# Vision transformer block with patch embedding, attention and top-two expert feed-forward

A Trainium2 kernel in raw Bass, and a series of changes to it. Each change is traced through the code, then its result is given.

The kernel handles 16 images as eight pairs of 98 tokens: patch convolution, layer norm, 12-head attention and output projection, then a second norm and top-2 routing to eight experts. Each of the five engines runs its own program, and named semaphores order the engines' sharing of SBUF buffers and of the eight banks of `ps`. The first four pairs are embedded ahead of a step loop, in which attention, projection and routing for different pairs overlap; the q, k and v weights are split into high and low parts from `raw`. Routed rows are scattered to `slots` in DRAM, reloaded per expert, and sent through the gate, up and down matmuls. Most expert halves are scattered to `parts` and added back from there, while the halves in `ONCHIP` are added through membership matmuls in `combine`.

## The inputs

The reference program's inputs, by name, type and shape:

~~~text
x: float32 [16, 3, 112, 112]
L0_tok_conv_w: float32 [192, 3, 16, 16]
L0_tok_conv_b: float32 [192]
L0_tok_pos_table: float32 [1024, 192]
L0_attn_W_Q: float32 [12, 192, 64]
L0_attn_b_Q: float32 [12, 64]
L0_attn_W_K: float32 [12, 192, 64]
L0_attn_b_K: float32 [12, 64]
L0_attn_W_V: float32 [12, 192, 64]
L0_attn_b_V: float32 [12, 64]
L0_attn_W_O: float32 [12, 64, 192]
L0_attn_b_O: float32 [192]
L0_ffn_gate_w: float32 [8, 192]
L0_ffn_w13: float32 [8, 1024, 192]
L0_ffn_w2: float32 [8, 192, 512]
L0_ffn_norm_w: float32 [8, 192]
~~~

## The kernel

This version passes the check below. Parts that the changes do not touch are left out, as marked.

~~~python
from contextlib import ExitStack
import numpy as np
import concourse.bass as bass
from concourse import mybir
IMAGES, CHANNELS, SIDE, PATCH = 16, 3, 112, 16
PER_SIDE = SIDE // PATCH
TOK = PER_SIDE * PER_SIDE
D = 192
DA, DR = 128, 64
HEADS, DH = 12, 64
QKV = HEADS * DH
HP = HEADS // 2
EXPERTS, TOPK, HID = 8, 2, 512
N = IMAGES * TOK
CAP = -(-5 * TOPK * N // (4 * EXPERTS))
GRID = 32
PT = 2 * TOK
PAIRS = IMAGES // 2
PH = 4
SLOT = 64
EVEN = TOK + 1
KC = CHANNELS * PATCH * PATCH // 128
STRIDE = 256
EROWS = (CAP + 1) // 2
EC = 2 * EROWS
JT = HID // 128
XW = D + 4
LAID = 112
ONCHIP = ((EXPERTS - 2, 0), (EXPERTS - 2, 1), (EXPERTS - 1, 0), (EXPERTS - 1, 1))
PARTS = 2
QUARTERS = 4
FAR = float(1 << 20)
LN_EPS, RMS_EPS = 1e-5, 1e-6
RMS_GAIN, RMS_BIAS = 1.0 + RMS_EPS / 4, LN_EPS * RMS_EPS / 4
IGNORE = -100000.0
def vit_block(nc, patches, conv_w, w_qkv, w_o, w13, w2, by_column, by_row, before, masking, blank, zeros, numbers, out):
    f32, f32r, bf16, u32 = mybir.dt.float32, mybir.dt.float32r, mybir.dt.bfloat16, mybir.dt.uint32
    ALU, ACT, AX = mybir.AluOpType, mybir.ActivationFunctionType, mybir.AxisListType
    slots = nc.dram_tensor("slots", [EXPERTS * STRIDE, XW], f32, kind="Internal").ap()
    parts = nc.dram_tensor("parts", [TOPK * N + EXPERTS * STRIDE, D], f32, kind="Internal").ap()
    with ExitStack() as ctx:
        def sb(name, shape, dt=f32):
            return ctx.enter_context(nc.sbuf_tensor(name, shape, dt))
        def sem(name):
            return ctx.enter_context(nc.semaphore(name))
# ... lines 46 to 65 left out
        xp = sb("xp", [128, PH, KC, PT])
        h = sb("h", [PT, PAIRS, D])
        y = sb("y", [PT, 2, D])
        yA = sb("yA", [128, 2, PH, 128], f32r)
        yR = sb("yR", [128, PH, 128], f32r)
        qT = sb("qT", [128, HP, PH, 2, SLOT])
        kT = sb("kT", [128, HP, PH, 2, TOK])
        v = sb("v", [128, PH, QKV])
        stats = sb("stats", [PT, 2, 6])
        mv = sb("mv", [PT, 2, 2])
        ve = sb("ve", [PT, 2])
        rstd = sb("rstd", [PT, 2])
        sm = sb("sm", [128, 2, HEADS, TOK])
        prob = sb("prob", [128, 2, HEADS, SLOT])
        smax = sb("smax", [128, HEADS])
        ssum = sb("ssum", [128, 2, HEADS])
        srec = sb("srec", [128, 2, HEADS])
        probT = sb("probT", [128, HP, 2, TOK])
        zs = sb("zs", [128, 2, HP, PT])
        bvx = sb("bvx", [128, HP, PT])
        h2 = sb("h2", [PT, PH, D])
# ... lines 87 to 112 left out
        RAW = 2 * W13 + 2
# ... lines 114 to 131 left out
        ps = ctx.enter_context(nc.psum_tensor("ps", [128, 8, 512], f32))
# ... lines 133 to 156 left out
        zehi_ready, zelo_ready, sg_ready, hT_ready = (sem(x) for x in ("zehi_ready", "zelo_ready", "sg_ready", "hT_ready"))
        ehi_ready, elo_ready, toke_ready, ye_ready = (sem(x) for x in ("ehi_ready", "elo_ready", "toke_ready", "ye_ready"))
        sent = [[sem(f"sent{j}{r}") for r in range(2)] for j in range(2)]
        ld_numbers = sem("ld_numbers")
        ld_part = [[sem(f"ld_part{k}{b}") for b in range(PARTS)] for k in range(TOPK)]
        member_ready, yohi_ready, yolo_ready, combined = (sem(x) for x in ("member_ready", "yohi_ready", "yolo_ready", "combined"))
        out_ready, stored = sem("out_ready"), sem("stored")
        CA = KC // 2
        FIRST, LAST = range(PH), range(PH, PAIRS)
        block = ctx.enter_context(nc.Block())
        def conv_bank(p):
            return PH + p if p < PH else 6
        def yt_bank(p):
            return p if p < PH else 7 if p < PAIRS - 2 else p % 2
        STEPS = range(-2, PAIRS + 3)
        def in_pairs(p):
            return 0 <= p < PAIRS
        def embedded(s):
            return (s + PH + 2,) if -2 <= s < 2 else ()
        def quarter(t, b):
            n = PAIRS // QUARTERS
            return t[b * n * PT:(b + 1) * n * PT, :].rearrange("(p q) d -> q p d", q=PT)
        def quarter_of(t, b):
            n = PAIRS // QUARTERS
            return t[:, b * n:(b + 1) * n, :]
        def all_sent(engine):
            for j in range(2):
                for r in range(2):
                    engine.wait_ge(sent[j][r], 16 * (EXPERTS // 2 - 1))
        def load_part(engine, k, b):
            n = PAIRS // PARTS
            rows_ = parts[k * N + b * n * PT:k * N + (b + 1) * n * PT, :]
            engine.dma_start(part[:, k, b * n:(b + 1) * n, :], rows_.rearrange("(p q) d -> q p d", q=PT)).then_inc(ld_part[k][b], 16)
        @block.sync
        def _(sp):
            def load_w13(e, j):
                sp.dma_start(raw13[j], w13[e]).then_inc(ld_w[j], 16)
            def load_w2(e, j):
                sp.dma_start(w2s[:, j], w2[e]).then_inc(ld_d[j], 16)
            def load_slots(e, j):
                sp.dma_start(xe[:, j], slots[bass.ds(e * STRIDE, STRIDE), :].rearrange("(p two) d -> p two d", two=2)).then_inc(ld_e[j], 16)
            sp.dma_start(convw[:, 0:CA], conv_w[:, 0:CA]).then_inc(ld_conv[0], 16)
            sp.dma_start(xp[:, 0], patches[0]).then_inc(ld_x[0], 16)
            sp.dma_start(convw[:, CA:KC], conv_w[:, CA:KC]).then_inc(ld_conv[1], 16)
            for p in FIRST[1:]:
                sp.dma_start(xp[:, p], patches[p]).then_inc(ld_x[p], 16)
            for w in range(3):
                sp.dma_start(raw[:, w * 2 * QKV:(w + 1) * 2 * QKV], w_qkv[w]).then_inc(ld_qkv[w], 16)
            for p in FIRST:
                sp.wait_ge(conv_done, p + 1)
                sp.dma_start(xp[:, p], patches[PH + p]).then_inc(ld_x[p], 16)
            sp.dma_start(wo[:], w_o).then_inc(ld_wo, 16)
            for e in range(EXPERTS):
                sp.dma_start(slots[e * STRIDE:(e + 1) * STRIDE, :], blank[e * STRIDE:(e + 1) * STRIDE, :]).then_inc(zeroed, 16)
            sp.dma_start(parts[0:TOPK * N, :].rearrange("(q n) d -> q (n d)", q=LAID), zeros).then_inc(zeroed, 16)
            sp.wait_ge(wlo_ready, 3)
            for j in range(2):
                load_w13(j, j)
            sp.wait_ge(conv_done, PAIRS)
            for j in range(2):
                load_w2(j, j)
            sp.dma_start(tokens_row[:], numbers).then_inc(ld_numbers, 16)
            for a in range(2):
                for k in range(TOPK):
                    sp.wait_ge(scattered[a][k], 16 * PAIRS // 2)
            load_slots(0, 0)
            load_slots(1, 1)
            for e in range(EXPERTS - 2):
                j = e % 2
                sp.wait_ge(elo_ready, e + 1)
                sp.wait_ge(zelo_ready, e + 1)
                load_w13(e + 2, j)
                sp.wait_ge(et_done, e + 1)
                sp.wait_ge(toke_ready, e + 1)
                load_slots(e + 2, j)
                if e >= 1:
                    sp.wait_ge(down_done, 2 * e)
                    load_w2(e + 1, 1 - j)
            sp.wait_ge(down_done, 2 * (EXPERTS - 2))
            load_w2(EXPERTS - 1, 1)
            all_sent(sp)
            for b in range(PARTS):
                for k in range(TOPK):
                    load_part(sp, k, b)
            for b in range(QUARTERS):
                sp.wait_ge(out_ready, b + 1)
                sp.dma_start(quarter(out, b), quarter_of(base, b)).then_inc(stored, 16)
            sp.wait_ge(stored, 16 * QUARTERS)
        @block.tensor
        def _(pe):
            mm = nc.tensor.matmul
            def conv(p):
                pe.wait_ge(ld_x[p % PH], 16 * (1 + p // PH))
                if p >= PH:
                    pe.wait_ge(h_ready, p)
                if p == PAIRS - 1:
                    pe.wait_ge(h2T_ready, 1)
                for c in range(KC):
                    if p == 0 and c % CA == 0:
                        pe.wait_ge(ld_conv[c // CA], 16)
                    last = mm(ps[0:PT, conv_bank(p), 0:D], xp[:, p % PH, c, :], convw[:, c, :], start=(c == 0), stop=(c == KC - 1))
                last.then_inc(conv_done, 1)
            def transpose_y(p):
                bank = yt_bank(p)
                pe.wait_ge(y_ready, p + 1)
                if p == PH:
                    pe.wait_ge(h_ready, PH)
                    pe.wait_ge(bo_ready, 1)
                elif p == PH + 1:
                    pe.wait_ge(ylo_ready, p)
                elif p > PH:
                    pe.wait_ge(sm_ready, PH)
                nc.tensor.transpose(ps[:, bank, 0:PT], y[:, p % 2, 0:DA], ident[0:PT, 0:PT])
                nc.tensor.transpose(ps[0:DR, bank, 128:128 + PT], y[:, p % 2, DA:D], ident[0:PT, 0:PT]).then_inc(yt_done, 1)
# ... lines 271 to 282 left out
                    mm(o, yR[:, q, :], wqkv[:, 2, 0, 1, c], start=False, stop=False)
                    last = mm(o, yR[:, q, :], wqkv[:, 2, 1, 1, c], start=False, stop=True)
                last.then_inc(v_done, 1)
            def queries_keys(half):
                pe.wait_ge(ylo_ready, PH * (half + 1))
                for n in range(2 * HP):
                    w, hp = n // HP, n % HP
                    if half and n == 2:
                        pe.wait_ge(z_ready, PH - 1)
                    if not half and hp == 0:
                        pe.wait_ge(wlo_ready, w + 1)
                    if n >= 4:
                        if n - 4 < HP:
                            pe.wait_ge(q_ready, HP * half + n - 3)
                        else:
                            pe.wait_ge(k_ready, HP * half + n - 3 - HP)
                    c = slice(128 * hp, 128 * (hp + 1))
                    o = ps[:, (0, 1, 4, 5)[n % 4], 0:2 * PH * EVEN].rearrange("p (s t) -> p s t", t=EVEN)
                    def tokens(t):
                        return t.rearrange("p a (i s) -> p (a i) s", i=2)[:, :, 0:EVEN]
                    mm(o, wqkv[:, w, 0, 0, c], tokens(yA[:, 0]), start=True, stop=False)
                    mm(o, wqkv[:, w, 0, 0, c], tokens(yA[:, 1]), start=False, stop=False)
                    mm(o, wqkv[:, w, 1, 0, c], tokens(yA[:, 0]), start=False, stop=False)
                    mm(o, wqkv[:, w, 0, 1, c], tokens(yR[:]), start=False, stop=False)
                    mm(o, wqkv[:, w, 1, 1, c], tokens(yR[:]), start=False, stop=True).then_inc(qk_done, 1)
# ... lines 308 to 330 left out
            def outputs(p):
# ... lines 332 to 334 left out
                for hp in range(HP):
                    for i in range(2):
                        r = slice(SLOT * i, SLOT * (i + 1))
                        for a in range(2):
                            hd = 2 * hp + a
                            last = mm(ps[DH * a:DH * (a + 1), 4 + i, hp * TOK:(hp + 1) * TOK], v[r, p % PH, DH * hd:DH * (hd + 1)], probT[r, hp, a, :],
                                      start=True, stop=True)
                last.then_inc(z_done, 1)
            def project(p):
                pe.wait_ge(z_ready, p + 1)
                if p >= 1:
                    pe.wait_ge(h2T_ready, p)
                pe.wait_ge(h_ready, PAIRS - 1 if p == 0 else PAIRS)
                for c in range(HP):
                    last = mm(ps[0:PT, 6, 0:D], zs[:, p % 2, c, :], wo[:, c, :], start=(c == 0), stop=(c == HP - 1))
                last.then_inc(wo_done, 1)
            def transpose_h2(p):
                pe.wait_ge(h2_ready, p + 1)
                for c in range(2):
                    last = nc.tensor.transpose(ps[0:D // 2, 6, 256 + c * PT:256 + (c + 1) * PT], h2[:, p % PH, c * D // 2:(c + 1) * D // 2], ident[0:PT, 0:PT])
                last.then_inc(h2t_done, 1)
            def logits(p):
                pe.wait_ge(h2T_ready, p + 1)
                if p >= 1:
                    pe.wait_ge(before_read, p)
                else:
                    pe.wait_ge(ylo_ready, PH + 2)
                for c in range(2):
                    last = mm(ps[0:PT, 7, 256:256 + EXPERTS], h2T[:, c, :], gatec[:, c, :], start=(c == 0), stop=(c == 1))
                last.then_inc(lg_done, 1)
            def count_before(p):
                pe.wait_ge(both_ready, p + 1)
                if p >= 1:
                    pe.wait_ge(seen_ready, p)
                mm(ps[0:PT, 7, 264:264 + EXPERTS], earlier[:], both[:, p % 2, :], start=True, stop=False)
                mm(ps[0:PT, 7, 264:264 + EXPERTS], ones[:], seen[:], start=False, stop=True).then_inc(before_done, 1)
            def bias_values():
                pe.wait_ge(ld_wo, 16)
                pe.wait_ge(bvx_ready, 1)
                pe.wait_ge(h_ready, PH)
                for c in range(HP):
                    mm(ps[0:PT, 7, 0:D], bvx[:, c, :], wo[:, c, :], start=(c == 0), stop=(c == HP - 1))
                for c in range(2):
                    last = mm(ps[0:D // 2, 7, 256:256 + EXPERTS], mean[:], gatew[:, c, :], start=(c == 0), stop=(c == 1))
                last.then_inc(bo_done, 1)
            def keep_busy(n, bank):
                for _ in range(n):
                    mm(ps[:, bank, :], filler[:, 0:128], filler[:], start=True, stop=True)
            pe.wait_ge(filler_ready, 1)
            keep_busy(8, 0)
            for p in FIRST:
                conv(p)
                if p == PH - 2:
                    pe.wait_ge(ld_columns, 16)
                    transpose_y(0)
            for p in FIRST[1:-1]:
                transpose_y(p)
            keep_busy(8, conv_bank(0))
            transpose_y(PH - 1)
            keep_busy(6, conv_bank(0))
            pe.wait_ge(all_zeroed, 1)
            queries_keys(0)
            pe.wait_ge(ld_before, 16)
            pe.wait_ge(ld_masks, 16)
            for s in STEPS:
                if in_pairs(s):
                    transpose_p(s)
                if in_pairs(s + 2) and s != PH - 2:
                    scores(s + 2)
                if s in (0, 1, 2):
# ... lines 405 to 430 left out
            def transpose_x(e, j):
                for r in range(2):
                    c = r * EROWS
                    nc.tensor.transpose(ps[:, j, c:c + EROWS], xe[0:EROWS, j, r, 0:DA], ident[0:EROWS, 0:EROWS])
                    last = nc.tensor.transpose(ps[0:DR, j, EC + c:EC + c + EROWS], xe[0:EROWS, j, r, DA:D], ident[0:EROWS, 0:EROWS])
                last.then_inc(et_done, 1)
            def gate_up(e):
                j = e % 2
                pe.wait_ge(zehi_ready, e + 1)
                pe.wait_ge(elo_ready, e + 1)
                for jt in range(JT):
                    if e >= 1:
                        pe.wait_ge(hT_ready, JT * (e - 1) + jt + 1)
                    for u in range(2):
                        o = ps[:, 2 + jt, u * EC:(u + 1) * EC]
                        w = slice(u * HID + 128 * jt, u * HID + 128 * (jt + 1))
                        mm(o, wsp[:, j, 0, 0, w], zeA[:, j, 0, :], start=True, stop=False)
                        mm(o, wsp[:, j, 1, 0, w], zeA[:, j, 0, :], start=False, stop=False)
                        if jt == 0 and u == 0:
                            pe.wait_ge(zelo_ready, e + 1)
                        mm(o, wsp[:, j, 0, 0, w], zeA[:, j, 1, :], start=False, stop=False)
                        mm(o, wsp[:, j, 0, 1, w], zeR[:, j, :], start=False, stop=False)
                        last = mm(o, wsp[:, j, 1, 1, w], zeR[:, j, :], start=False, stop=True)
                    last.then_inc(gu_done, 1)
            def down(e):
                j = e % 2
                pe.wait_ge(hT_ready, JT * (e + 1))
                pe.wait_ge(ld_d[j], 16 * (e // 2 + 1))
                for r in range(2):
                    if (e - 1, r) in ONCHIP:
                        pe.wait_ge(yolo_ready, ONCHIP.index((e - 1, r)) + 1)
                    elif e >= 1:
                        pe.wait_ge(ye_ready, 2 * (e - 1) + r + 1)
                    for jt in range(JT):
                        last = mm(ps[0:EROWS, 6 + r, 0:D], hT[:, j, jt, r * EROWS:(r + 1) * EROWS], w2s[:, j, jt, :],
                                  start=(jt == 0), stop=(jt == JT - 1))
                    last.then_inc(down_done, 1)
# ... lines 468 to 470 left out
            keep_busy(4, 2)
            def combine(i):
                pe.wait_ge(member_ready, i + 1)
                pe.wait_ge(yolo_ready, i + 1)
                if i == 0:
                    pe.wait_ge(zelo_ready, EXPERTS)
                    pe.wait_ge(hT_ready, JT * (EXPERTS - 1) + 2)
                for p in range(PAIRS):
                    o = ps[0:PT, p // 2, (p % 2) * D:(p % 2 + 1) * D]
                    mm(o, member[:, i, p * PT:(p + 1) * PT], yo[:, i, 0, :], start=(i == 0 and p % 2 == 0), stop=False)
                    last = mm(o, member[:, i, p * PT:(p + 1) * PT], yo[:, i, 1, :], start=False, stop=(i == len(ONCHIP) - 1 and p % 2 == 1))
                    if i == len(ONCHIP) - 1 and p % 2:
                        last.then_inc(combined, 1)
            gate_up(0)
            for e in range(EXPERTS - 2):
                gate_up(e + 1)
                pe.wait_ge(ld_e[e % 2], 16 * (e // 2 + 2))
                pe.wait_ge(zelo_ready, e + 1)
                transpose_x(e + 2, e % 2)
                down(e)
            down(EXPERTS - 2)
            gate_up(EXPERTS - 1)
            for i in range(2):
                combine(i)
            down(EXPERTS - 1)
            for i in range(2, len(ONCHIP)):
                combine(i)
        @block.scalar
        def _(act):
            A = nc.scalar.activation
            act.dma_start(columns[:], by_column).then_inc(ld_columns, 16)
            act.dma_start(rowwise[:], by_row).then_inc(ld_rowwise, 16)
            act.dma_start(earlier[:], before).then_inc(ld_before, 16)
            act.dma_start(masks[:], masking).then_inc(ld_masks, 16)
            def y_hi(p):
                act.wait_ge(yt_done, p + 1)
                q, bank = p % PH, yt_bank(p)
                A(yA[:, 0, q, :].rearrange("q (i s) -> q i s", i=2)[:, :, 0:TOK], ps[:, bank, 0:PT].rearrange("q (i t) -> q i t", i=2), ACT.Copy)
                A(yR[0:DR, q, :].rearrange("q (i s) -> q i s", i=2)[:, :, 0:TOK], ps[0:DR, bank, 128:128 + PT].rearrange("q (i t) -> q i t", i=2),
                  ACT.Copy).then_inc(yhi_ready, 1)
            def queries_keys(half, some):
                for n in some:
                    w, hp = n // HP, n % HP
                    act.wait_ge(qk_done, 2 * HP * half + n + 1)
                    o = ps[:, (0, 1, 4, 5)[n % 4], 0:2 * PH * EVEN].rearrange("p (s t) -> p s t", t=EVEN)
                    if not w:
                        A(qT[:, hp].rearrange("q a i s -> q (a i) s")[:, :, 0:TOK], o[:, :, 0:TOK], ACT.Identity,
                          bias=bq[:, hp:hp + 1]).then_inc(q_ready, 1)
            def split_qkv(w):
                act.wait_ge(ld_qkv[w], 16)
                A(wqkv[:, w, 0].rearrange("q c n -> q (c n)"), raw[:, 2 * QKV * w:2 * QKV * (w + 1)], ACT.Copy).then_inc(whi_ready, 1)
            def diagonal(p):
                act.wait_ge(pt_done, p + 1)
                if p >= 1:
                    act.wait_ge(z_done, p)
                A(probT[:].rearrange("k (b h) a t -> k b (h a) t", b=2), ps[:, 2:4, 0:384].rearrange("k b (h q) -> k b h q", q=SLOT)[:, :, :, 0:TOK],
                  ACT.Copy).then_inc(pt_ready, 1)
            def weigh_second(p):
                act.wait_ge(gap_ready, p + 1)
                if p >= 2:
                    act.wait_ge(bscale_ready, p - 1)
                act.wait_ge(scale2_ready, p + 1)
                A(ratio[:, p % 2:p % 2 + 1], gap[:, p % 2:p % 2 + 1], ACT.Exp, scale=scale2[:, p % PH, 0:1]).then_inc(ratio_ready, 1)
            def exponentials(p):
                act.wait_ge(sm_ready, p + 1)
                if p >= 2:
                    act.wait_ge(pt_done, p - 1)
                A(prob[:, p % 2, :, 0:TOK], sm[:, p % 2], ACT.Exp, scale=DH ** -0.5).then_inc(exp_ready, 1)
            def values(p):
                act.wait_ge(v_done, p + 1)
                A(v[:, p % PH, :].rearrange("r (j n) -> r j n", j=2), ps[:, 2:4, 0:384], ACT.Copy).then_inc(v_ready, 1)
            def outputs(p):
                act.wait_ge(z_done, p + 1)
                if p >= 2:
                    act.wait_ge(wo_done, p - 1)
                A(zs[:, p % 2].rearrange("q h (i t) -> q i h t", i=2), ps[:, 4:6, 0:HP * TOK].rearrange("q i (h t) -> q i h t", t=TOK), ACT.Copy).then_inc(z_ready, 1)
# ... lines 547 to 556 left out
            def transposed_h2(p):
                act.wait_ge(h2t_done, p + 1)
                if p >= 1:
                    act.wait_ge(lg_done, p)
                A(h2T[:], ps[0:D // 2, 6, 256:256 + 2 * PT].rearrange("q (c t) -> q c t", c=2), ACT.Copy).then_inc(h2T_ready, 1)
            def bases_of(p):
                act.wait_ge(bscale_ready, p + 1)
                A(base[:, p, :], h2[:, p % PH, :], ACT.Identity, scale=bscale[:, p % PH, 0:1], bias=bscale[:, p % PH, 1:2]).then_inc(base_ready, 1)
            def split_hi(e, c):
                j = e % 2
                if c == 0:
                    act.wait_ge(ld_w[j], 16 * (e // 2 + 1))
                A(wsp[:, j, 0, c, :], raw13[j][:, c * W13:(c + 1) * W13], ACT.Copy).then_inc(ehi_ready, 1)
# ... lines 570 to 611 left out
            def x_hi(e):
                j = e % 2
                act.wait_ge(et_done, e + 1)
                A(zeA[:, j, 0, :], ps[:, j, 0:EC], ACT.Copy, scale=raw13[j][:, 2 * W13:2 * W13 + 1])
                A(zeR[0:DR, j, :], ps[0:DR, j, EC:2 * EC], ACT.Copy, scale=raw13[j][0:DR, 2 * W13 + 1:2 * W13 + 2]).then_inc(zehi_ready, 1)
            def silu(e, jt):
                act.wait_ge(gu_done, JT * e + jt + 1)
                if e >= 1:
                    act.wait_ge(hT_ready, JT * (e - 1) + jt + 1)
                A(sg[:, jt, :], ps[:, 2 + jt, 0:EC], ACT.Silu).then_inc(sg_ready, 1)
            def weigh(e):
                j = e % 2
                act.wait_ge(toke_ready, e + 1)
                for r in range(2):
                    act.wait_ge(down_done, 2 * e + r + 1)
                    if (e, r) in ONCHIP:
                        A(yo[:, ONCHIP.index((e, r)), 0, :], ps[0:EROWS, 6 + r, 0:D], ACT.Copy, scale=cwe[:, e, r:r + 1]).then_inc(yohi_ready, 1)
                        continue
                    if e >= 2:
                        act.wait_ge(sent[j][r], 16 * (e // 2))
                    A(ye[0:EROWS, j, r, :], ps[0:EROWS, 6 + r, 0:D], ACT.Copy, scale=cwe[:, e, r:r + 1]).then_inc(ye_ready, 1)
            for e in range(2):
# ... lines 634 to 638 left out
                    silu(e + 1, jt)
                    if jt < 2:
                        split_hi(e + 2, jt)
                x_hi(e + 2)
                weigh(e)
            weigh(EXPERTS - 2)
            for jt in range(JT):
                silu(EXPERTS - 1, jt)
            weigh(EXPERTS - 1)
        @block.gpsimd
        def _(pool):
            P = nc.gpsimd
            P.memset(filler[:], 0.0).then_inc(filler_ready, 1)
            P.memset(mhalf[:], -0.5)
            P.memset(yA[:].bitcast(f32), 0.0)
            P.memset(yR[:].bitcast(f32), 0.0).then_inc(y_zeroed, 1)
            P.memset(qT[:], 0.0)
            P.memset(prob[:], 0.0)
            P.memset(row[:], 0.0)
# ... lines 658 to 660 left out
            pool.wait_ge(all_zeroed, 1)
            n = 0
            def power(out_, tmp, in_, scale, eps):
                nonlocal n
                P.tensor_scalar(tmp, in_, scale, eps, ALU.mult, ALU.add).then_inc(pool_seq, 1)
                n += 1
                pool.wait_ge(pool_seq, n)
                return P.tensor_tensor(out_, tmp, mhalf[:, 0:1], ALU.pow)
            def norm(p):
                a = slice(p % 2, p % 2 + 1)
                pool.wait_ge(mv_ready, p + 1)
                power(rstd[:, a], ve[:, a], mv[:, p % 2, 1:2], 1.0, LN_EPS).then_inc(rstd_ready, 1)
            def scales2(p):
                nonlocal n
                a, q = p % 2, p % PH
                pool.wait_ge(mv2_ready, p + 1)
                P.tensor_scalar(ve2[:, a, 0:1], mv2[:, a, 1:2], 1.0, LN_EPS, ALU.mult, ALU.add).then_inc(pool_seq, 1)
                P.tensor_scalar(ve2[:, a, 1:2], mv2[:, a, 1:2], RMS_GAIN, RMS_BIAS, ALU.mult, ALU.add).then_inc(pool_seq, 1)
                P.tensor_scalar(shift2[:, q, 0:1], mv2[:, a, 0:1], -1.0, 0.0, ALU.mult, ALU.add).then_inc(pool_seq, 1)
                pool.wait_ge(pool_seq, n + 3)
                P.tensor_tensor(scale2[:, q, :], ve2[:, a, :], mhalf[:], ALU.pow).then_inc(pool_seq, 1)
                n += 4
                pool.wait_ge(pool_seq, n)
                P.tensor_tensor(shift2[:, q, 1:2], shift2[:, q, 0:1], scale2[:, q, 1:2], ALU.mult).then_inc(scale2_ready, 1)
            def biased(p):
                pool.wait_ge(y_ready, p + 1)
                pool.wait_ge(bo_ready, 1)
                P.tensor_tensor(h[:, p, :], h[:, p, :], bo[:], ALU.add).then_inc(hb_ready, 1)
            def scatter(p):
                pool.wait_ge(row_ready, p + 1)
                pool.wait_ge(slot_ready, p + 1)
                if p == 0:
                    pool.wait_ge(zeroed, 16 * (EXPERTS + 1))
                for k in range(TOPK):
                    P.indirect_dma_start(slots, bass.IndirectOffsetOnAxis(slot[:, p % PH, k:k + 1], 0), row[:, p % 2, k, :], None,
                                         bounds_check=EXPERTS * STRIDE - 1, oob_is_err=False).then_inc(scattered[p % 2][k], 16)
            for p in FIRST:
                norm(p)
            for s in STEPS:
                for p in embedded(s - 1):
                    norm(p)
                if in_pairs(s):
                    biased(s)
                if in_pairs(s - 3):
                    scatter(s - 3)
                if in_pairs(s - 1):
# ... lines 707 to 710 left out
            for e in range(EXPERTS):
                for r in range(2):
# ... lines 713 to 716 left out
                    P.indirect_dma_start(parts, bass.IndirectOffsetOnAxis(toke[:, e, r:r + 1], 0), ye[0:EROWS, e % 2, r, :], None,
                                         bounds_check=TOPK * N + EXPERTS * STRIDE - 1, oob_is_err=True).then_inc(sent[e % 2][r], 16)
        @block.vector
        def _(dve):
            V = nc.vector
            n = 0
            def mark(ins):
                nonlocal n
                n += 1
                ins.then_inc(dve_seq, 1)
                return n
            def then(ins):
                dve.wait_ge(dve_seq, mark(ins))
            def embed(p):
                dve.wait_ge(conv_done, p + 1)
                V.tensor_tensor(h[:, p, :], ps[0:PT, conv_bank(p), 0:D], posb[:], ALU.add).then_inc(h_ready, 1)
                dve.wait_ge(h_ready, p + 1)
                then(V.bn_stats(stats[:, p % 2, :], h[:, p, :]))
                V.bn_aggr(mv[:, p % 2, :], stats[:, p % 2, :]).then_inc(mv_ready, 1)
            def norm(p):
                dve.wait_ge(rstd_ready, p + 1)
                if p >= 2:
                    dve.wait_ge(yt_done, p - 1)
                V.tensor_scalar(y[:, p % 2, :], h[:, p, :], mv[:, p % 2, 0:1], rstd[:, p % 2:p % 2 + 1], ALU.subtract, ALU.mult).then_inc(y_ready, 1)
            def y_lo(p):
                dve.wait_ge(yhi_ready, p + 1)
                q, bank = p % PH, yt_bank(p)
                def two(t):
                    return t.rearrange("q (i s) -> q i s", i=2)
                V.tensor_tensor(two(yA[:, 1, q, :])[:, :, 0:TOK], two(ps[:, bank, 0:PT]), two(yA[:, 0, q, :].bitcast(f32))[:, :, 0:TOK], ALU.subtract)
                V.tensor_tensor(two(yR[DR:128, q, :])[:, :, 0:TOK], two(ps[0:DR, bank, 128:128 + PT]), two(yR[0:DR, q, :].bitcast(f32))[:, :, 0:TOK],
                                ALU.subtract).then_inc(ylo_ready, 1)
            def keys(half, some):
                for hp in some:
                    m = HP + hp
                    dve.wait_ge(qk_done, 2 * HP * half + m + 1)
                    o = ps[:, (0, 1, 4, 5)[m % 4], 0:2 * PH * EVEN].rearrange("q (s t) -> q s t", t=EVEN)
                    V.tensor_scalar(kT[:, hp].rearrange("q p i t -> q (p i) t"), o[:, :, 0:TOK], bk[:, hp:hp + 1], None, ALU.add).then_inc(k_ready, 1)
            def soften(p):
                a = p % 2
                masked = ps[:, 0:2, 0:3 * PT].rearrange("q b (h t) -> q b h t", t=TOK)
                largest = smax[:].rearrange("q (b h) -> q b h", b=2)
                dve.wait_ge(s_done, p + 1)
                then(V.reduce_max(largest, masked, AX.X))
                if p >= 2:
                    dve.wait_ge(exp_ready, p - 1)
                V.tensor_tensor(sm[:, a].rearrange("q (b h) t -> q b h t", b=2), masked, largest[:, :, :, None].to_broadcast([128, 2, 6, TOK]),
                                ALU.subtract).then_inc(sm_ready, 1)
            def normalise(p):
                a = p % 2
                dve.wait_ge(exp_ready, p + 1)
                then(V.reduce_sum(ssum[:, a, :], prob[:, a, :, 0:TOK], AX.X))
                then(V.reciprocal(srec[:, a, :], ssum[:, a, :]))
                V.tensor_tensor(prob[:, a, :, 0:TOK], prob[:, a, :, 0:TOK], srec[:, a, :, None].to_broadcast([128, HEADS, TOK]), ALU.mult).then_inc(p_ready, 1)
            def residual_and_choose(p, r):
                a = r % 2
# ... lines 773 to 787 left out
                if in_pairs(r):
                    dve.wait_ge(dve_seq, largest)
                    if r >= 2:
                        dve.wait_ge(ratio_ready, r - 1)
                    V.tensor_scalar(gap[:, a:a + 1], top[:, a, 1:2], top[:, a, 0:1], None, ALU.subtract).then_inc(gap_ready, 1)
                    V.max_index(topi[:, a, :], top[:, a, :], lg).then_inc(index_ready, 1)
                if in_pairs(p):
                    dve.wait_ge(dve_seq, moments)
                    V.bn_aggr(mv2[:, p % 2, :], stats2[:, p % 2, :]).then_inc(mv2_ready, 1)
                if in_pairs(r):
                    dve.wait_ge(index_ready, r + 1)
# ... lines 799 to 804 left out
            def place_rows(r):
                a, q = r % 2, r % PH
                dve.wait_ge(before_done, r + 1)
                V.tensor_tensor(picked[:], oneh[:, a], ps[0:PT, 7, 264:264 + EXPERTS][:, None, :].to_broadcast([PT, TOPK, EXPERTS]), ALU.mult).then_inc(before_read, 1)
                dve.wait_ge(ratio_ready, r + 1)
                total = mark(V.tensor_scalar(wsum[:], ratio[:, a:a + 1], 1.0, None, ALU.add))
                dve.wait_ge(before_read, r + 1)
                placed = mark(V.reduce_sum(place[:], picked[:], AX.X))
                dve.wait_ge(dve_seq, total)
                halves = mark(V.reciprocal(share[:, a, 0:1], wsum[:]))
                dve.wait_ge(dve_seq, placed)
                V.tensor_scalar(far[:], place[:], float(CAP), FAR, ALU.is_ge, ALU.mult)
                slotted = mark(V.tensor_tensor(slotf[:], first[:, a, :], place[:], ALU.add))
                dve.wait_ge(dve_seq, halves)
                shared = mark(V.tensor_scalar(share[:, a, 1:2], ratio[:, a:a + 1], share[:, a, 0:1], None, ALU.mult))
                if r >= 2:
                    for k in range(TOPK):
                        dve.wait_ge(scattered[a][k], 16 * (r // 2))
                dve.wait_ge(dve_seq, slotted)
                filed = mark(V.tensor_tensor(slot[:, q, :], slotf[:], far[:], ALU.add))
                dve.wait_ge(dve_seq, shared)
                V.scalar_tensor_tensor(row[:, a, :, D], place[:], float(CAP), share[:, a, :], ALU.is_lt, ALU.mult).then_inc(slot_ready, 1)
                dve.wait_ge(dve_seq, filed)
                dve.wait_ge(slot_ready, r + 1)
                then(V.reduce_sum(csum[:], row[:, a, :, D], AX.X))
                dve.wait_ge(scale2_ready, r + 1)
                V.tensor_scalar(bscale[:, q, 0:1], csum[:], scale2[:, q, 0:1], 1.0, ALU.mult, ALU.add)
                V.scalar_tensor_tensor(bscale[:, q, 1:2], csum[:], scale2[:, q, 0:1], shift2[:, q, 0:1], ALU.mult, ALU.mult).then_inc(bscale_ready, 1)
            def split_lo(e, half):
                j = e % 2
                dve.wait_ge(ehi_ready, 2 * e + half + 1)
                last = V.tensor_tensor(wsp[:, j, 1, half, :], raw13[j][:, half * W13:(half + 1) * W13], wsp[:, j, 0, half, :].bitcast(f32), ALU.subtract)
                if half:
                    last.then_inc(elo_ready, 1)
            def split_qkv(w, c):
                dve.wait_ge(whi_ready, w + 1)
                last = V.tensor_tensor(wqkv[:, w, 1, c, :], raw[:, (2 * w + c) * QKV:(2 * w + c + 1) * QKV], wqkv[:, w, 0, c, :].bitcast(f32), ALU.subtract)
                if c:
                    last.then_inc(wlo_ready, 1)
# ... lines 844 to 848 left out
            norm(1)
            embed(2)
            split_qkv(0, 0)
            norm(2)
            embed(3)
            for p in FIRST[:-1]:
                y_lo(p)
            norm(3)
            split_qkv(0, 1)
            y_lo(3)
            for w in (1, 2):
                for c in range(2):
                    split_qkv(w, c)
            dve.wait_ge(ld_columns, 16)
            dve.wait_ge(all_zeroed, 1)
            keys(0, range(HP))
            for s in STEPS:
                if s == PH - 1:
                    normalise(PH)
                if in_pairs(s - 3):
                    place_rows(s - 3)
                if in_pairs(s + 2) and s != PH - 2:
                    soften(s + 2)
                for p in embedded(s - 1):
                    norm(p)
                if s == -1:
                    dve.wait_ge(bo_done, 1)
                    V.tensor_tensor(bo[:], ps[0:PT, 7, 0:D], bo[:], ALU.add)
                    V.tensor_tensor(gatec[:], gatew, ps[0:D // 2, 7, None, 256:256 + EXPERTS].to_broadcast([D // 2, 2, EXPERTS]), ALU.subtract).then_inc(bo_ready, 1)
                if s in (0, 1, 2):
                    y_lo(PH + s)
                if s == PAIRS - 1:
                    split_lo(0, 0)
# ... lines 882 to 893 left out
            def x_lo(e):
# ... lines 895 to 900 left out
                V.scalar_tensor_tensor(zeR[DR:128, j, :], ps[0:DR, j, EC:2 * EC], raw13[j][0:DR, 2 * W13 + 1:2 * W13 + 2], zeR[0:DR, j, :].bitcast(f32),
                                       ALU.mult, ALU.subtract).then_inc(zelo_ready, 1)
            def gated(e, jt):
                dve.wait_ge(sg_ready, JT * e + jt + 1)
                V.tensor_tensor(hT[:, e % 2, jt, :], sg[:, jt, :], ps[:, 2 + jt, EC:2 * EC], ALU.mult).then_inc(hT_ready, 1)
            dve.wait_ge(v_done, PAIRS)
            for k in range(TOPK):
# ... lines 908 to 910 left out
            def members(i):
                e, r = ONCHIP[i]
                V.tensor_scalar(member[:, i, :], tokens_row[:], xe[0:EROWS, e % 2, r, D + 2:D + 3], None, ALU.is_equal).then_inc(member_ready, 1)
            def weigh_lo(i):
                e, r = ONCHIP[i]
                dve.wait_ge(yohi_ready, i + 1)
                V.scalar_tensor_tensor(yo[:, i, 1, :], ps[0:EROWS, 6 + r, 0:D], cwe[:, e, r:r + 1], yo[:, i, 0, :].bitcast(f32),
                                       ALU.mult, ALU.subtract).then_inc(yolo_ready, 1)
            for e in range(2):
                x_lo(e)
            for jt in range(JT):
                gated(0, jt)
            for e in range(EXPERTS - 2):
                for jt in range(JT):
                    gated(e + 1, jt)
                    if jt < 2:
                        split_lo(e + 2, jt)
                x_lo(e + 2)
            dve.wait_ge(ld_numbers, 16)
            for i in range(len(ONCHIP)):
                members(i)
            for i in range(2):
                weigh_lo(i)
            for jt in range(JT):
                gated(EXPERTS - 1, jt)
            for i in range(2, len(ONCHIP)):
                weigh_lo(i)
            n4 = PAIRS // PARTS
            for b in range(PARTS):
                for k in range(TOPK):
                    dve.wait_ge(ld_part[k][b], 16)
                    added = mark(V.tensor_tensor(base[:, n4 * b:n4 * (b + 1), :], base[:, n4 * b:n4 * (b + 1), :], part[:, k, n4 * b:n4 * (b + 1), :], ALU.add))
                    dve.wait_ge(dve_seq, added)
            for b in range(QUARTERS):
                dve.wait_ge(combined, b + 1)
                V.tensor_tensor(quarter_of(base, b), quarter_of(base, b), ps[0:PT, b, 0:2 * D].rearrange("q (p d) -> q p d", p=2), ALU.add).then_inc(out_ready, 1)
def kernel(x, L0_tok_conv_w, L0_tok_conv_b, L0_tok_pos_table, L0_attn_W_Q, L0_attn_b_Q, L0_attn_W_K, L0_attn_b_K,
# ... lines 948 to 950 left out
    A = np.asarray
# ... lines 952 to 956 left out
    def rows(a):
        return np.broadcast_to(A(a).reshape(1, -1), (PT, A(a).size))
    def parts(w):
        return np.concatenate([w[:DA], np.concatenate([w[DA:], w[DA:]])], axis=1)
    def qkv(w):
        return parts(A(w).transpose(1, 0, 2).reshape(D, QKV))
    def head_bias(b):
        return A(b).reshape(HP, 128).T
# ... lines 965 to 975 left out
    arrays = {
# ... lines 977 to 983 left out
        "by_row": np.concatenate([pos, rows(L0_tok_conv_b), rows(L0_attn_b_O), rows(np.tile(np.arange(EXPERTS, dtype=np.float32), TOPK)),
                                  number], axis=1),
        "before": np.triu(np.ones((PT, PT), np.float32), 1).astype(mybir.dt.np(mybir.dt.bfloat16)),
        "masking": np.concatenate([np.eye(128), np.tile(causal, (1, 2 * 3))], axis=1).astype(mybir.dt.np(mybir.dt.bfloat16)),
# ... lines 988 to 993 left out
    for name, a in arrays.items():
        feed[name] = np.ascontiguousarray(a)
        args.append(nc.dram_tensor(name, feed[name].shape, mybir.dt.from_np(feed[name].dtype), kind="ExternalInput").ap())
    out = nc.dram_tensor("out", (N, D), mybir.dt.float32, kind="ExternalOutput").ap()
# ... lines 998 to 1001 left out
~~~

## The check

Each version is built for the chip and then run in the instruction-level simulator with its race detector on. The run must end, and the outputs must be finite and agree with the reference within bounds. A version can fail by a data race (a PSUM bank conflict among them), a semaphore race, a deadlock, NaN or inf, wrong values, a read of memory that it has not written, or a refusal by the build. The simulator fills memory that was never written with NaN and refuses most reads of bytes that still belong to an earlier tile.

## Change 1, to the kernel above

~~~diff
--- before.py
+++ after.py
@@ -200,9 +200,9 @@
             sp.dma_start(convw[:, CA:KC], conv_w[:, CA:KC]).then_inc(ld_conv[1], 16)
             for p in FIRST[1:]:
                 sp.dma_start(xp[:, p], patches[p]).then_inc(ld_x[p], 16)
-            for w in range(3):
-                sp.dma_start(raw[:, w * 2 * QKV:(w + 1) * 2 * QKV], w_qkv[w]).then_inc(ld_qkv[w], 16)
             for p in FIRST:
+                if p < 3:
+                    sp.dma_start(raw[:, p * 2 * QKV:(p + 1) * 2 * QKV], w_qkv[p]).then_inc(ld_qkv[p], 16)
                 sp.wait_ge(conv_done, p + 1)
                 sp.dma_start(xp[:, p], patches[PH + p]).then_inc(ld_x[p], 16)
             sp.dma_start(wo[:], w_o).then_inc(ld_wo, 16)
~~~

The change takes the three w_qkv loads out of their own loop on the sync queue and issues each just before the conv_done wait of one of the first three patch reloads. Two things are to be checked: whether conv_done reaches 1 and 2 without needing ld_qkv[1] or ld_qkv[2], and whether each slice of raw has landed under its own ld_qkv count before split_qkv reads it.

On the tensor queue `conv(0)`, `conv(1)` and `conv(2)` stand before `transpose_y(0)`. They wait for `filler_ready`, for `ld_x[0]` to `ld_x[2]` at 16 and, in `conv(0)`, for both `ld_conv` counts; the `if p >= PH:` wait does not apply. The sync queue issues the DMAs behind these counts before the changed loop. So `conv_done` reaches 3 with no part of `raw` involved. Slice 1 goes out after count 1 and slice 2 after count 2. All three loads are out before the wait for count 4, whose `conv(3)` stands behind `transpose_y(0)`.

Each load fills 1536 columns of `raw` and is the only DMA that adds to its `ld_qkv[p]`. The scalar `split_qkv(w)` waits for `ld_qkv[w]` at 16 and reads exactly columns `2 * QKV * w:2 * QKV * (w + 1)`. By the Trainium skill's page on DMA, the full 16 means that all data has landed. The vector `split_qkv` waits for `whi_ready`, which the scalar copies add behind that wait. A slice issued later only delays its readers.

Verdict: it passes the check.

Result: the version passed the check.

## Change 2, to the kernel above

~~~diff
--- before.py
+++ after.py
@@ -26,7 +26,7 @@
 JT = HID // 128
 XW = D + 4
 LAID = 112
-ONCHIP = ((EXPERTS - 2, 0), (EXPERTS - 2, 1), (EXPERTS - 1, 0), (EXPERTS - 1, 1))
+ONCHIP = ((EXPERTS - 2, 1), (EXPERTS - 1, 0), (EXPERTS - 1, 1))
 PARTS = 2
 QUARTERS = 4
 FAR = float(1 << 20)
@@ -180,9 +180,9 @@
             n = PAIRS // QUARTERS
             return t[:, b * n:(b + 1) * n, :]
         def all_sent(engine):
-            for j in range(2):
-                for r in range(2):
-                    engine.wait_ge(sent[j][r], 16 * (EXPERTS // 2 - 1))
+            for r in range(2):
+                engine.wait_ge(sent[0][r], 16 * (EXPERTS // 2 - r))
+                engine.wait_ge(sent[1][r], 16 * (EXPERTS // 2 - 1))
         def load_part(engine, k, b):
             n = PAIRS // PARTS
             rows_ = parts[k * N + b * n * PT:k * N + (b + 1) * n * PT, :]
@@ -236,8 +236,7 @@
             load_w2(EXPERTS - 1, 1)
             all_sent(sp)
             for b in range(PARTS):
-                for k in range(TOPK):
-                    load_part(sp, k, b)
+                load_part(sp, 0, b)
             for b in range(QUARTERS):
                 sp.wait_ge(out_ready, b + 1)
                 sp.dma_start(quarter(out, b), quarter_of(base, b)).then_inc(stored, 16)
@@ -490,10 +489,9 @@
                 down(e)
             down(EXPERTS - 2)
             gate_up(EXPERTS - 1)
-            for i in range(2):
-                combine(i)
+            combine(0)
             down(EXPERTS - 1)
-            for i in range(2, len(ONCHIP)):
+            for i in range(1, len(ONCHIP)):
                 combine(i)
         @block.scalar
         def _(act):
@@ -645,6 +643,9 @@
             for jt in range(JT):
                 silu(EXPERTS - 1, jt)
             weigh(EXPERTS - 1)
+            all_sent(act)
+            for b in range(PARTS):
+                load_part(act, 1, b)
         @block.gpsimd
         def _(pool):
             P = nc.gpsimd
@@ -929,11 +930,10 @@
             dve.wait_ge(ld_numbers, 16)
             for i in range(len(ONCHIP)):
                 members(i)
-            for i in range(2):
-                weigh_lo(i)
+            weigh_lo(0)
             for jt in range(JT):
                 gated(EXPERTS - 1, jt)
-            for i in range(2, len(ONCHIP)):
+            for i in range(1, len(ONCHIP)):
                 weigh_lo(i)
             n4 = PAIRS // PARTS
             for b in range(PARTS):
~~~

The change drops (EXPERTS - 2, 0) from ONCHIP, so that half travels through parts, and moves the second load_part stream to the scalar queue. Two things are to be checked: whether the thresholds in all_sent cover every scatter into parts, and whether the ye_ready, yohi_ready and yolo_ready counts awaited in down, combine and weigh_lo match the shorter ONCHIP.

`weigh` skips the write of `ye` only for halves in `ONCHIP`, so half (6, 0) now gets one, after `sent[0][0]` reaches 48 and its slot is free. The scatter of a half adds 16 to `sent[e % 2][r]`. With `r` = 0, experts 0, 2, 4 and 6 bring `sent[0][0]` to 64; `sent[0][1]` gets 48 from 0, 2 and 4; experts 1, 3 and 5 give 48 to each `sent[1][r]`. `all_sent` waits for 64, 48, 48 and 48, every scatter. Sync and scalar each make these waits before loading `parts`, and together raise all four `ld_part` counts.

`ye_ready` collects 12 from experts 0 to 5 and a thirteenth from (6, 0). `down(7)` waits for 13 before refilling bank 6, and for `yolo_ready` 1 before bank 7, since (6, 1) has index 0. `weigh` adds `yohi_ready` 1, 2, 3 for (6, 1), (7, 0), (7, 1), and `weigh_lo(0)` to `weigh_lo(2)` wait for these counts. `weigh_lo(0)` precedes `gated(7, ...)` and needs `weigh(6)`, which waits for `toke_ready` 7, `down(6)` and `sent[0][0]` 48; the `hT_ready` 30 of `combine(0)` needs `gate_up(7)` and `silu(7, ...)`. None of these needs `down(7)`, so `combine(0)` ahead of it closes no circle. `combine(2)` raises `combined` to 4.

Verdict: it passes the check.

Result: the version passed the check.

## Change 3, on top of change 1

~~~diff
--- before.py
+++ after.py
@@ -72,9 +72,9 @@
         kT = sb("kT", [128, HP, PH, 2, TOK])
         v = sb("v", [128, PH, QKV])
         stats = sb("stats", [PT, 2, 6])
-        mv = sb("mv", [PT, 2, 2])
-        ve = sb("ve", [PT, 2])
-        rstd = sb("rstd", [PT, 2])
+        mv = sb("mv", [PT, PH, 2])
+        ve = sb("ve", [PT, PH])
+        rstd = sb("rstd", [PT, PH])
         sm = sb("sm", [128, 2, HEADS, TOK])
         prob = sb("prob", [128, 2, HEADS, SLOT])
         smax = sb("smax", [128, HEADS])
@@ -163,16 +163,19 @@
         out_ready, stored = sem("out_ready"), sem("stored")
         CA = KC // 2
         FIRST, LAST = range(PH), range(PH, PAIRS)
+        EARLY = PH + 2
         block = ctx.enter_context(nc.Block())
         def conv_bank(p):
-            return PH + p if p < PH else 6
+            return PH + p if p < PH else p if p < EARLY else 6
         def yt_bank(p):
             return p if p < PH else 7 if p < PAIRS - 2 else p % 2
         STEPS = range(-2, PAIRS + 3)
         def in_pairs(p):
             return 0 <= p < PAIRS
         def embedded(s):
-            return (s + PH + 2,) if -2 <= s < 2 else ()
+            return (s + EARLY + 2,) if -2 <= s < 0 else ()
+        def normed(s):
+            return (s + PH + 1,) if -1 <= s < 3 else ()
         def quarter(t, b):
             n = PAIRS // QUARTERS
             return t[b * n * PT:(b + 1) * n * PT, :].rearrange("(p q) d -> q p d", q=PT)
@@ -247,10 +250,10 @@
             mm = nc.tensor.matmul
             def conv(p):
                 pe.wait_ge(ld_x[p % PH], 16 * (1 + p // PH))
-                if p >= PH:
+                if p >= EARLY:
                     pe.wait_ge(h_ready, p)
-                if p == PAIRS - 1:
-                    pe.wait_ge(h2T_ready, 1)
+                elif p >= PH:
+                    pe.wait_ge(h_ready, p - PH + 1)
                 for c in range(KC):
                     if p == 0 and c % CA == 0:
                         pe.wait_ge(ld_conv[c // CA], 16)
@@ -289,6 +292,8 @@
                     w, hp = n // HP, n % HP
                     if half and n == 2:
                         pe.wait_ge(z_ready, PH - 1)
+                    if not half and n in (2, 3):
+                        pe.wait_ge(h_ready, PH + n - 1)
                     if not half and hp == 0:
                         pe.wait_ge(wlo_ready, w + 1)
                     if n >= 4:
@@ -344,7 +349,7 @@
                 pe.wait_ge(z_ready, p + 1)
                 if p >= 1:
                     pe.wait_ge(h2T_ready, p)
-                pe.wait_ge(h_ready, PAIRS - 1 if p == 0 else PAIRS)
+                pe.wait_ge(h_ready, PAIRS)
                 for c in range(HP):
                     last = mm(ps[0:PT, 6, 0:D], zs[:, p % 2, c, :], wo[:, c, :], start=(c == 0), stop=(c == HP - 1))
                 last.then_inc(wo_done, 1)
@@ -389,9 +394,10 @@
                     transpose_y(0)
             for p in FIRST[1:-1]:
                 transpose_y(p)
-            keep_busy(8, conv_bank(0))
+            for p in range(PH, EARLY):
+                conv(p)
             transpose_y(PH - 1)
-            keep_busy(6, conv_bank(0))
+            keep_busy(6, 7)
             pe.wait_ge(all_zeroed, 1)
             queries_keys(0)
             pe.wait_ge(ld_before, 16)
@@ -667,9 +673,9 @@
                 pool.wait_ge(pool_seq, n)
                 return P.tensor_tensor(out_, tmp, mhalf[:, 0:1], ALU.pow)
             def norm(p):
-                a = slice(p % 2, p % 2 + 1)
+                a = slice(p % PH, p % PH + 1)
                 pool.wait_ge(mv_ready, p + 1)
-                power(rstd[:, a], ve[:, a], mv[:, p % 2, 1:2], 1.0, LN_EPS).then_inc(rstd_ready, 1)
+                power(rstd[:, a], ve[:, a], mv[:, p % PH, 1:2], 1.0, LN_EPS).then_inc(rstd_ready, 1)
             def scales2(p):
                 nonlocal n
                 a, q = p % 2, p % PH
@@ -694,7 +700,7 @@
                 for k in range(TOPK):
                     P.indirect_dma_start(slots, bass.IndirectOffsetOnAxis(slot[:, p % PH, k:k + 1], 0), row[:, p % 2, k, :], None,
                                          bounds_check=EXPERTS * STRIDE - 1, oob_is_err=False).then_inc(scattered[p % 2][k], 16)
-            for p in FIRST:
+            for p in range(EARLY):
                 norm(p)
             for s in STEPS:
                 for p in embedded(s - 1):
@@ -732,12 +738,12 @@
                 V.tensor_tensor(h[:, p, :], ps[0:PT, conv_bank(p), 0:D], posb[:], ALU.add).then_inc(h_ready, 1)
                 dve.wait_ge(h_ready, p + 1)
                 then(V.bn_stats(stats[:, p % 2, :], h[:, p, :]))
-                V.bn_aggr(mv[:, p % 2, :], stats[:, p % 2, :]).then_inc(mv_ready, 1)
+                V.bn_aggr(mv[:, p % PH, :], stats[:, p % 2, :]).then_inc(mv_ready, 1)
             def norm(p):
                 dve.wait_ge(rstd_ready, p + 1)
                 if p >= 2:
                     dve.wait_ge(yt_done, p - 1)
-                V.tensor_scalar(y[:, p % 2, :], h[:, p, :], mv[:, p % 2, 0:1], rstd[:, p % 2:p % 2 + 1], ALU.subtract, ALU.mult).then_inc(y_ready, 1)
+                V.tensor_scalar(y[:, p % 2, :], h[:, p, :], mv[:, p % PH, 0:1], rstd[:, p % PH:p % PH + 1], ALU.subtract, ALU.mult).then_inc(y_ready, 1)
             def y_lo(p):
                 dve.wait_ge(yhi_ready, p + 1)
                 q, bank = p % PH, yt_bank(p)
@@ -856,6 +862,8 @@
             norm(3)
             split_qkv(0, 1)
             y_lo(3)
+            for p in range(PH, EARLY):
+                embed(p)
             for w in (1, 2):
                 for c in range(2):
                     split_qkv(w, c)
@@ -869,7 +877,7 @@
                     place_rows(s - 3)
                 if in_pairs(s + 2) and s != PH - 2:
                     soften(s + 2)
-                for p in embedded(s - 1):
+                for p in normed(s):
                     norm(p)
                 if s == -1:
                     dve.wait_ge(bo_done, 1)
~~~

The change runs the convolutions and embeddings of pairs PH and PH + 1 before the step loop, in banks 4 and 5, and gives mv, ve and rstd PH slots. Two things are to be checked: whether every write to banks 4 and 5 follows the embed that reads their previous sums, and whether each mv and rstd slot is read by norm before it is rewritten.

`conv(4)` writes bank 4 after `h_ready` 1, so `embed(0)` has read it; `conv(5)` writes bank 5 after `h_ready` 2. The next tensor writes go elsewhere: `transpose_y(3)` to bank 3, `keep_busy(6, 7)` to bank 7, which `embed(3)` had read before `y_ready` 4, then n = 0 and 1 of `queries_keys(0)` to banks 0 and 1. For n = 2 the new wait is `h_ready` 5, for n = 3 it is 6: `embed(4)` and `embed(5)` are done. Those embeds follow `y_lo(3)` on the vector queue and need no query matmul. Attention's writes to both banks come later on the tensor queue.

Each slot of `mv` is written twice, by `embed(p)` and `embed(p + 4)`. `y_lo(3)` waits for `yhi_ready` 4, which needs `yt_done` 4 and so `y_ready` 4: the first four `norm` calls are over before `embed(4)`. GpSimd rewrites an `rstd` slot only after `mv_ready` 5 or more. Pairs 4 to 7 then hold four different slots. `conv(7)` no longer waits for `h2T_ready`, so `h_ready` at `PAIRS` in `project(0)` closes no circle.

Verdict: it passes the check.

Result: the version passed the check.
